# A change to a kernel

A Trainium2 kernel in raw Bass. Each change is traced through the code before it is run; then its result is given, and at the end why.

## The inputs

From the reference program:

~~~python
kernel_name = 'mk_flamingo_gated_d1_seqx_r4_5b9086'
~~~

The reference program's inputs, by name, type and shape:

~~~text
x: float32 [4, 512, 256]
ctx_1024: float32 [4, 512, 256]
g_xattn: float32 [1]
g_ffn: float32 [1]
L0_xattn_Wq: float32 [256, 256]
L0_xattn_bq: float32 [256]
L0_xattn_Wk: float32 [256, 256]
L0_xattn_bk: float32 [256]
L0_xattn_Wv: float32 [256, 256]
L0_xattn_bv: float32 [256]
L0_xattn_Wo: float32 [256, 256]
L0_xattn_bo: float32 [256]
L0_ffn_q_node_w: float32 [15, 256]
L0_ffn_q_node_b: float32 [15]
L0_ffn_q_w1: float32 [16, 256, 64]
L0_ffn_q_b1: float32 [16, 64]
L0_ffn_q_w2: float32 [16, 64, 256]
L0_ffn_q_b2: float32 [16, 256]
L0_ffn_k_node_w: float32 [15, 256]
L0_ffn_k_node_b: float32 [15]
L0_ffn_k_w1: float32 [16, 256, 64]
L0_ffn_k_b1: float32 [16, 64]
L0_ffn_k_w2: float32 [16, 64, 256]
L0_ffn_k_b2: float32 [16, 256]
L0_ffn_v_node_w: float32 [15, 256]
L0_ffn_v_node_b: float32 [15]
L0_ffn_v_w1: float32 [16, 256, 64]
L0_ffn_v_b1: float32 [16, 64]
L0_ffn_v_w2: float32 [16, 64, 256]
L0_ffn_v_b2: float32 [16, 256]
~~~

## The kernel

This version passes the check below. Parts that the changes do not touch are left out, as marked.

~~~python
import concourse.bass as bass
from concourse import mybir
from contextlib import ExitStack
F32 = mybir.dt.float32
BF16 = mybir.dt.bfloat16
I32 = mybir.dt.int32
ALU = mybir.AluOpType
ACT = mybir.ActivationFunctionType
AX = mybir.AxisListType
P = 128
B, S, D = 4, 512, 256
H, HD = 16, 16
TB = S // P
T = B * TB
KT = D // P
HG = 4
NG = H // HG
STRIP = 32
LEAVES, HID, DEPTH = 16, 64, 4
# ... lines 20 to 25 stand in the diff
K_PARTS = [0, 1, 2, 0, 1, 0]
ROWS = HD * len(Q_PARTS)
# ... lines 28 to 35 left out
MAX_BANKS, EXP_BANKS = 2, 3
PV_LAG = 3
def build(nc, x, ctxt, g_x, g_f, wq, bq, wk, bk, wv, bv, wo, bo, trees, out):
    xr = x.rearrange("b (t p) d -> b p t d", p=P)
# ... lines 40 to 46 stand in the diff
        def sb(name, shape, dt=F32):
            return stack.enter_context(nc.sbuf_tensor(name, shape, dt))
        def pb(name, shape, dt=F32):
            return stack.enter_context(nc.psum_tensor(name, shape, dt))
# ... lines 51 to 58 stand in the diff
        WKT = sb("WKT", [P, KT, D])
# ... lines 60 to 74 stand in the diff
        trib = sb("trib", [P, P], BF16)
        onesb = sb("onesb", [P, P], BF16)
        iota_row = sb("iota_row", [P, P])
        iota_part = sb("iota_part", [P, 1])
        iota_t = sb("iota_t", [P, T])
        bias = sb("bias", [P, 2, KT])
# ... lines 81 to 85 left out
        mv = sb("mv", [P, TB, 2])
        ve = sb("ve", [P, TB])
        y0 = sb("y0", [P, TB])
        nt = sb("nt", [P, 2, TB])
        MX = sb("MX", [P, 2, NG, TB, HG])
        MR = sb("MR", [P, 2, TB, H])
# ... lines 92 to 103 stand in the diff
        used = [0]
        def carve(region, cols, dt=F32):
            words = cols * (2 if dt == BF16 else 4) // 4
            used[0] += words
            part = region[:, used[0] - words:used[0]]
            return part if dt == F32 else part.bitcast(dt)
        vaf = VA[:, :, :, :, :].rearrange("p a t h c -> p (a t h c)")
        TS = T * SETS
        GO = carve(vaf, TS * NODES + 0, BF16).rearrange("p (n k) -> p n k", k=NODES)
        LV = [carve(vaf, TS * 2 ** d, BF16).rearrange("p (n k) -> p n k", k=2 ** d) for d in (1, 2, 3, 4)]
        CUM = [carve(vaf, TS * LEAVES, BF16) for _ in range(2)]
        RK = carve(vaf, TS * LEAVES)
        ONE16 = carve(vaf, LEAVES)
        TOT = carve(vaf, SETS * LEAVES)
        CEND = carve(vaf, SETS * LEAVES)
# ... lines 119 to 156 stand in the diff
        rd = sb("rd", [P, 2, 2])
        ps_exp = pb("ps_exp", [P, EXP_BANKS, 512])
        ps_max = pb("ps_max", [P, MAX_BANKS, 512])
        ps_pv = pb("ps_pv", [P, 512])
        ps_a = pb("ps_a", [P, 512])
        ps_d = pb("ps_d", [P, 512])
        def ps_y(i):
            return ps_a if i % 2 == 0 else ps_d
# ... lines 165 to 167 left out
        c_in = [sem(f"c_in{b}") for b in range(B)]
        w_in = [sem(f"w_in{n}") for n in range(4)]
        small_in = sem("small_in")
        node_in = sem("node_in")
# ... lines 172 to 175 left out
        a_full, a_free = sem("a_full"), sem("a_free")
        d_full, d_free = sem("d_full"), sem("d_free")
        xn_ready = sem("xn_ready")
        chain_dve, chain_act, chain_pool = sem("chain_dve"), sem("chain_act"), sem("chain_pool")
        parts_ready = sem("parts_ready")
        parts_out = [sem(f"parts_out{n}") for n in range(2)]
        qk_in = [sem(f"qk_in{n}") for n in range(2)]
        max_full, max_free = sem("max_full"), sem("max_free")
        mp_ready = sem("mp_ready")
        mt_in = [sem(f"mt_in{n}") for n in range(2)]
        exp_full, exp_free = sem("exp_full"), sem("exp_free")
        cut_done = sem("cut_done")
# ... lines 188 to 204 stand in the diff
        def front(b):
            return [("a", ("xt", b, 0)), ("d", ("xt", b, 1)), ("a", ("ct", b, 0)), ("d", ("ct", b, 1)),
# ... lines 207 to 220 left out
        turn = {}
# ... lines 222 to 227 left out
        scratch = dict(a=ps_a, d=ps_d)
        def claim(pe, what):
# ... lines 230 to 240 stand in the diff
            sp.dma_start(X[:, 2 * TB:3 * TB, :], xr[2]).then_inc(x_in[2], 16)
            sp.dma_start(X[:, 3 * TB:4 * TB, :], xr[3]).then_inc(x_in[3], 16)
            def bounce(b):
                for c in range(4):
                    sp.wait_ge(parts_ready, 4 * b + c + 1)
                    sp.dma_start(parts_dram[b, c // 2, :, P * (c % 2):P * (c % 2 + 1), :].rearrange("n p s -> p n s"),
                                 PARTS[:, c, :, :]).then_inc(parts_out[c // 2], 16)
                if b >= 2:
                    sp.wait_ge(exp_full, NU * NG * (b - 1))
                for s, used in enumerate((Q_PARTS, K_PARTS)):
                    sp.wait_ge(parts_out[s], 32 * (b + 1))
                    for g, n in enumerate(used):
                        sp.dma_start(QK[HD * g:HD * (g + 1), b % 2, s, :].rearrange("p (h s) -> p h s", h=H),
                                     parts_dram[b, s, n].rearrange("(h p) s -> p h s", p=HD)).then_inc(qk_in[b % 2], 16)
# ... lines 255 to 261 stand in the diff
                    sp.dma_start(QK[ROWS + n:ROWS + n + 1, b % 2, 0, :].rearrange("p (h s) -> p h s", h=H),
                                 MT[H * n:H * (n + 1), :]).then_inc(mt_in[b % 2], 16)
            load_ctx(1)
# ... lines 265 to 270 stand in the diff
                if b + 1 < B:
# ... lines 272 to 280 stand in the diff
                        sp.dma_start(W1[:, LEAVES * 2 * HID * s:LEAVES * 2 * HID * (s + 1)].rearrange("p (l n) -> p l n", l=LEAVES),
                                     trees[s][2].rearrange("l (p j) h -> p l (j h)", j=2)).then_inc(w1_in, 16)
            for s in range(SETS):
                if s == 0:
                    sp.wait_ge(exp_full, NU * NG * B)
                if s == 2:
                    sp.wait_ge(pv_done, TB * NG * B)
# ... lines 288 to 299 stand in the diff
            sp.wait_ge(out_done, 16 * T)
        @block.gpsimd
        def _(pool):
            links = 0
            def link(ins):
                nonlocal links
                links += 1
                ins.then_inc(chain_pool, 1)
                pool.wait_ge(chain_pool, links)
# ... lines 309 to 314 left out
            def small(dst, src):
                pool.dma_start(dst, src).then_inc(small_in, 16)
            small(gates[:, 0:1], g_x.to_broadcast([P, 1]))
            small(gates[:, 1:2], g_f.to_broadcast([P, 1]))
            small(bvb[:, :], bv.rearrange("(a d) -> a d", a=1).to_broadcast([P, D]))
            for s in range(SETS):
# ... lines 321 to 327 stand in the diff
                small(BO, bo.rearrange("(a p) -> p a", p=P))
# ... lines 329 to 360 left out
            def split(b):
# ... lines 362 to 370 stand in the diff
            split(1)
            for b in range(B):
                for hg in range(NG):
                    for j in range(TB):
                        last = max(u for u, (jj, _) in enumerate(EXP_UNITS) if jj == j)
                        pool.wait_ge(exp_free, NU * (NG * b + hg) + last + 1)
                        blk = PT[:, (NG * b + hg) % 2, :, START[j]:START[j] + P]
                        nc.gpsimd.affine_select(out=blk, in_=blk, compare_op=ALU.is_ge, fill=0.0, base=0,
                                                pattern=[[0, HG], [1, P]], channel_multiplier=-1).then_inc(cut_done, 1)
# ... lines 380 to 408 stand in the diff
            nc.scalar.activation(tg[:, :], gates[:, :], ACT.Tanh).then_inc(tanh_done, 1)
            def evac(what, dst, src, func=ACT.Copy, **kw):
                act.wait_ge(a_full, turn[what] + 1)
                nc.scalar.activation(dst, src, func, **kw).then_inc(a_free, 1)
            wide = ps_a[:, :].rearrange("p (a s) -> p a s", a=KT)
# ... lines 414 to 420 stand in the diff
                nc.scalar.activation(PARTS[:, c, 0, :], ps_a[:, :], ACT.Identity, bias=bias[:, s, 0:1],
                                     scale=QSCALE[s]).then_inc(a_free, 1)
            def evac_front(b):
                if b:
                    act.wait_ge(d_full, turn["k", b - 1, 1] + 1)
# ... lines 426 to 443 left out
            for b in range(B):
# ... lines 445 to 458 left out
                if b + 2 < B:
# ... lines 460 to 480 stand in the diff
                    if b:
                        act.wait_ge(s_full, TB * b)
                    for s in range(2):
                        act.wait_ge(ta_full, 2 * b + s + 1)
                        nc.scalar.activation(YT[s][:, 0, :], ps_exp[:, 0, :], ACT.Copy).then_inc(ta_free, 1)
# ... lines 486 to 498 left out
        def _(pe):
            pe.wait_ge(consts, 2)
            def transposes(what, srcs, idn=ident, dt=F32):
                ps = claim(pe, what)
                ps = ps[:, :] if dt == F32 else ps[:, :].bitcast(dt)
                at = 0
                for src in srcs:
                    k, m = src.shape[0], src.shape[1]
                    last = nc.tensor.transpose(ps[0:m, at:at + k], src, idn[0:k, 0:k])
                    at += k
                last.then_inc(filled[bank_of[what]], 1)
# ... lines 510 to 512 left out
            pe.wait_ge(wop_ready, 1)
# ... lines 514 to 529 stand in the diff
                        if m == 0:
                            pe.wait_ge(a_free, turn[what, b, 0] + 1)
                            pe.wait_ge(d_free, turn[what, b, 1] + 1)
# ... lines 533 to 548 left out
            def max_unit(b, n):
# ... lines 550 to 557 left out
                for a, h in enumerate(heads):
                    nc.tensor.matmul(ps[:, a, :], q_of(b, HG * hg + h, ROWS, P * i, P * (i + 1)),
                                     k_of(b, HG * hg + h, ROWS, 0, w), start=(a == 0), stop=False,
                                     skip_group_check=True)
# ... lines 562 to 595 left out
            def back_pe(b):
                pe.wait_ge(at_ready, NG * (b + 1))
                for u in range(2):
# ... lines 599 to 603 left out
                                                    start=(h == 0), stop=(h == NG - 1))
# ... lines 605 to 611 stand in the diff
                w = SETS * NODES
# ... lines 613 to 643 left out
            for half in range(2):
# ... lines 645 to 647 left out
                lo = w if half == 0 else 0
                nc.tensor.matmul(ps[:, lo:T // 2 * w], onesb[:, :],
                                 cum[:, T // 2 * w * half + lo - w:T // 2 * w * (half + 1) - w], start=False,
# ... lines 651 to 706 stand in the diff
                        pe.wait_ge(ta_free, 2 * b + 2)
# ... lines 708 to 722 left out
                    last.then_inc(p_full, 1)
# ... lines 724 to 736 stand in the diff
            links = 0
            def link(ins):
                nonlocal links
# ... lines 740 to 746 stand in the diff
                link(last)
                for t in range(TB):
                    last = nc.vector.bn_aggr(mv[:, t, :], stats[:, t, :])
                link(last)
                link(nc.vector.tensor_scalar(ve[:, :], mv[:, :, 1], EPS, None, ALU.add))
                link(nc.vector.tensor_scalar(y0[:, :].bitcast(I32), ve[:, :].bitcast(I32), 1, None,
                                             ALU.arith_shift_right))
                link(nc.vector.tensor_scalar(y0[:, :].bitcast(I32), y0[:, :].bitcast(I32), -1.0, float(0x5F3759DF),
                                             ALU.mult, ALU.add))
                for _ in range(4):
                    link(nc.vector.tensor_tensor(nt[:, 0, :], y0[:, :], y0[:, :], ALU.mult))
                    link(nc.vector.tensor_tensor(nt[:, 1, :], nt[:, 0, :], ve[:, :], ALU.mult))
# ... lines 759 to 777 stand in the diff
            def copy(dst, src):
                return lambda: nc.vector.tensor_copy(dst, src)
            wide = ps_d[:, :].rearrange("p (a s) -> p a s", a=KT)
            def evac_parts(what, c, s):
                dve.wait_ge(d_full, turn[what] + 1)
# ... lines 783 to 813 left out
            def split_max(b):
# ... lines 815 to 826 left out
                nc.vector.tensor_tensor(MP[:, :, 2, :], MR[:, 1, :, :], MP[:, :, 1, :],
                                        ALU.subtract).then_inc(mp_ready, 1)
            def normalise(b, hg):
                grp = NG * b + hg
# ... lines 831 to 839 stand in the diff
                for u in range(2):
                    evac(("o", b, u), lambda: nc.vector.scalar_tensor_tensor(
                        out=xb[:, 2 * u:2 * u + 2, :], in0=wide, scalar=tg[:, 0:1], in1=xb[:, 2 * u:2 * u + 2, :],
# ... lines 843 to 854 stand in the diff
                for t in range(TB):
# ... lines 856 to 858 left out
            nc.vector.tensor_scalar(bias[:, 0, :], bias[:, 0, :], QSCALE[0], None, ALU.mult).then_inc(bias_done, 1)
# ... lines 860 to 884 left out
            def fin_row(r):
                dve.wait_ge(o_full, r + 1)
# ... lines 887 to 893 stand in the diff
            link(nc.vector.tensor_scalar(LV[0][:, :, 0], GO[:, :, 0], -1.0, 1.0, ALU.mult, ALU.add))
# ... lines 895 to 900 left out
            src = sel
            for d in range(DEPTH):
                dst, m = CUM[d % 2], w * 2 ** d
# ... lines 904 to 909 left out
                src = dst
            dve.wait_ge(rank_full, 1)
            link(nc.vector.tensor_scalar(TOTI, ps_exp[:, 2, 0:w], P - 1.0, None, ALU.add))
            link(nc.vector.tensor_scalar(TOTI, TOTI, P.bit_length() - 1, None, ALU.arith_shift_right))
            link(nc.vector.tensor_copy(TOT, TOTI))
            for s in range(SETS):
                lo, hi = LEAVES * s, LEAVES * (s + 1)
                last = nc.vector.tensor_tensor_scan(CEND[:, lo:hi], ONE16, TOT[:, lo:hi], 0.0, ALU.mult, ALU.add)
            link(last)
            link(nc.vector.tensor_tensor(BEG, CEND, TOT, ALU.subtract))
            for half in range(2):
                last = nc.vector.scalar_tensor_tensor(
                    out=RK.rearrange("p (t n) -> p t n", t=T)[:, T // 2 * half:T // 2 * (half + 1), :],
                    in0=BEG.unsqueeze(1).to_broadcast([P, T // 2, w]), scalar=float(P),
                    in1=ps_exp[:, half, 0:T // 2 * w].rearrange("p (t n) -> p t n", n=w), op0=ALU.mult, op1=ALU.add)
# ... lines 925 to 946 stand in the diff
                    leq[:, s], CEND[:, LEAVES * s:LEAVES * (s + 1)].unsqueeze(1).to_broadcast([P, SLOTS, LEAVES]),
                    iota_row[:, 0:SLOTS].unsqueeze(2).to_broadcast([P, SLOTS, LEAVES]), ALU.is_le)
# ... lines 949 to 976 stand in the diff
                    if b:
                        dve.wait_ge(s_full, TB * b)
                    for s in range(2):
                        dve.wait_ge(td_full, 2 * b + s + 1)
                        nc.vector.tensor_copy(YT[s][:, 1, :], ps_exp[:, 1, :]).then_inc(td_free, 1)
# ... lines 982 to 998 left out
def XN2_TURN(b):
    return [4, 6, 7, 8][b]
# ... lines 1001 to 1003 left out
def kernel(**inputs):
# ... lines 1005 to 1010 left out
    for name in _INS:
        a = _np.ascontiguousarray(inputs[name])
        arrays[f"in_{name}_dram"] = a
        args.append(nc.dram_tensor(f"in_{name}_dram", a.shape, _mybir.dt.from_np(a.dtype), kind="ExternalInput").ap())
    out = nc.dram_tensor("out_dram", (B, S, D), _mybir.dt.float32, kind="ExternalOutput").ap()
    trees = [args[12 + 6 * s:18 + 6 * s] for s in range(SETS)]
# ... lines 1017 to 1019 left out
~~~

## The check

Each version is built for the chip and then run in the instruction-level simulator with its race detector on. The run must end, and the outputs must be finite and agree with the reference within bounds. A version can fail by a data race, a semaphore race, a deadlock, NaN or inf, wrong values, a read of memory that it has not written, or a refusal by the build. The simulator fills memory that was never written with NaN and refuses most reads of bytes that still belong to an earlier tile. The race detector takes semaphore waits and drains, with what follows from them, as order. Queue order serves between TensorE's matmuls and transposes, except in the row-tile case below; on another engine it does not order a compute instruction's write after an earlier compute instruction's read, whatever the distance. It also counts as data races, when nothing orders them, two engines on one PSUM bank and 32-partition quadrant, reads included; two matmuls from different row tiles of one tiling mode into one bank and quadrant; and two Pool instructions in which different Q7 cores both read or both write the same 16 partitions, the cores being counted from each operand's start partition. A wait on an engine's compute instruction covers its earlier compute instructions. Most reads of SBUF or PSUM bytes last written under another tensor's name are refused, padding included.

## Change 1, to the kernel above

~~~diff
--- before.py
+++ after.py
@@ -20,6 +20,12 @@
 NODES = LEAVES - 1
 SETS = 3
 SLOTS = B * S // P + LEAVES - 1
+NT = SETS * SLOTS
+PAIRS = (SLOTS + 1) // 2
+NP = SETS * PAIRS
+FILLS = -(-SLOTS * P // (B * S))
+GXR = 4
+YSR = 4
 EPS = 1e-5
 MASKED = -1e30
 Q_PARTS = [0, 0, 0, 1, 1, 2]
@@ -40,7 +46,7 @@
     cr = ctxt.rearrange("b (t p) d -> b p t d", p=P)
     outr = out.rearrange("b (t p) d -> b p t d", p=P)
     parts_dram = nc.dram_tensor("parts_dram", (B, 2, 3, D, S), BF16, kind="Internal").ap()
-    xs_dram = nc.dram_tensor("xs_dram", (B * S, D), F32, kind="Internal").ap()
+    xs_dram = [nc.dram_tensor(f"xs_dram{s}", (SLOTS * P, D), F32, kind="Internal").ap() for s in range(SETS)]
     ys_dram = [nc.dram_tensor(f"ys_dram{s}", (SLOTS * P, D), F32, kind="Internal").ap() for s in range(SETS)]
     stack = ExitStack()
     with stack:
@@ -51,8 +57,7 @@
         def sem(name):
             return stack.enter_context(nc.semaphore(name))
         X = sb("X", [P, T, D])
-        CX = sb("CX", [P, TB, D])
-        XN = sb("XN", [P, TB, D])
+        XS = sb("XS", [P, T, D])
         XT = sb("XT", [P, KT, S])
         CT = sb("CT", [P, KT, S])
         WQT = sb("WQT", [P, KT, D])
@@ -60,15 +65,13 @@
         WVT = sb("WVT", [P, KT, D])
         WOT = sb("WOT", [P, NG, D])
         NODET = sb("NODET", [P, KT, SETS * NODES])
-        B1T = sb("B1T", [HID, SETS * LEAVES])
+        B1T = sb("B1T", [2 * HID, SETS * LEAVES])
         Q32 = sb("Q32", [P, 4, S])
-        R1 = sb("R1", [P, 2, S])
         PARTS = sb("PARTS", [P, 4, 3, S], BF16)
         QK = sb("QK", [P, 2, 2, H * S], BF16)
         VA = sb("VA", [P, 2, TB, H, STRIP])
         PT = sb("PT", [P, 2, HG, SEEN])
         AT = sb("AT", [P, NG, S])
-        DEN = sb("DEN", [P, 2, S])
         ident = sb("ident", [P, P])
         identb = sb("identb", [P, P], BF16)
         maskb = sb("maskb", [P, P], BF16)
@@ -92,12 +95,15 @@
         MP = sb("MP", [P, TB, 3, H], BF16)
         MT = sb("MT", [3 * H, S], BF16)
         SC = sb("SC", [P, T, SETS * NODES])
+        POSI = sb("POSI", [P, T * SETS], I32)
+        LEAFI = MX[:, :, :, :, :].rearrange("p n g t h -> p (n g t h)").bitcast(I32)[:, 0:NT]
+        CX = [XS[:, TB * (B - 1):TB * B, :]] * (B - 1) + [Q32[:, 0:2, :].rearrange("p c (t d) -> p (c t) d", d=D)]
         pt0 = PT[:, 0, :, :].rearrange("p h s -> p (h s)")
         pt1 = PT[:, 1, :, :].rearrange("p h s -> p (h s)")
         RAW = [pt0[:, KT * D * n:KT * D * (n + 1)].rearrange("p (a d) -> p a d", a=KT) for n in range(4)]
         WOP = pt0[:, 4 * KT * D:4 * KT * D + KT * NG * HG * STRIP].rearrange("p (a h s c) -> p a h s c", a=KT, h=NG, s=HG)
         RAWN = pt1[0:SETS * NODES, 0:D]
-        RAWB1 = pt1[0:SETS * LEAVES, D:D + HID]
+        RAWB1 = pt1[0:SETS * LEAVES, D:D + 2 * HID]
         BO = pt1[:, 512:512 + KT]
         W1 = QK[:, 0, :, :].rearrange("p a n -> p (a n)").bitcast(F32)[:, 0:SETS * LEAVES * 2 * HID]
         W2 = [QK[:, 1, 0, :].bitcast(F32), QK[:, 1, 1, :].bitcast(F32), pt0[:, 0:LEAVES * D]]
@@ -119,38 +125,24 @@
         BEG = carve(vaf, SETS * LEAVES)
         POSF = carve(vaf, TS)
         TOTI = carve(vaf, SETS * LEAVES, I32)
-        TILEI = carve(vaf, TS, I32)
-        OFFI = carve(vaf, TS, I32)
-        TILEF = carve(vaf, TS)
-        OFFF = carve(vaf, TS)
-        IDXF = carve(vaf, SETS * 2 * SLOTS)
         LEAFF = carve(vaf, SETS * SLOTS)
-        assert used[0] <= vaf.shape[1]
+        assert used[0] <= vaf.shape[1] and SLOTS % 2
+        LEQ = Q32[:, 2:4, :].rearrange("p t d -> p (t d)")[:, 0:TS * SLOTS // 2].bitcast(BF16)
         used[0] = 0
-        cxf = CX[:, :, :].rearrange("p t d -> p (t d)")
-        POSI = carve(cxf, TS, I32)
-        IDX = carve(cxf, SETS * SLOTS, I32)
-        LEAFI = carve(cxf, SETS * SLOTS, I32)
-        OH = PARTS[:, :, :, :].rearrange("p c n s -> p (c n s)").rearrange("p (s t n) -> p s t n", s=SETS, t=T)
+        GX = carve(pt1, GXR * 2 * D).rearrange("p (n k d) -> p n k d", n=GXR, k=2)
+        GXT = carve(pt1, 2 * 2 * D).rearrange("p (n k a c) -> p n k a c", n=2, k=2, a=2)
+        W1S = carve(pt1, 2 * 2 * 2 * HID).rearrange("p (n k d) -> p n k d", n=2, k=2)
+        HT = carve(pt1, 2 * 2 * P).rearrange("p (n k d) -> p n k d", n=2, k=2)
+        assert used[0] <= pt1.shape[1]
         used[0] = 0
-        q32f = Q32[:, :, :].rearrange("p c s -> p (c s)")
-        RHS = carve(q32f, TS * 2 * SLOTS, BF16).rearrange("p (n a k) -> p n a k", a=2, k=SLOTS)
-        used[0] = 0
-        r1f = R1[:, :, :].rearrange("p c s -> p (c s)")
-        OHT = carve(r1f, TS * SLOTS, BF16).rearrange("p (n k) -> p n k", k=SLOTS)
-        LEQ = DEN[:, :, :].rearrange("p t d -> p (t d)")[:, 0:TS * SLOTS // 2].bitcast(BF16)
-        NT = SETS * SLOTS
-        used[0] = 0
-        GX = carve(pt1, 4 * D).rearrange("p (n d) -> p n d", n=4)
-        GXT = carve(pt1, 2 * D).rearrange("p (n a c) -> p n a c", n=2, a=2)
-        W1S = carve(pt1, 2 * 2 * HID).rearrange("p (n d) -> p n d", n=2)
-        HT = carve(pt1, 2 * P).rearrange("p (n d) -> p n d", n=2)
-        YS = carve(pt1, 4 * D).rearrange("p (n d) -> p n d", n=4)
-        YQK = vaf.rearrange("p (n a t d) -> p n a t d", n=2, a=2, t=TB)
-        YV = AT[:, :, :].rearrange("p g s -> p (g s)").rearrange("p (n t d) -> p n t d", n=2, t=TB)
+        partsf = PARTS[:, :, :, :].rearrange("p c n s -> p (c n s)").bitcast(F32)
+        YS = carve(partsf, YSR * 2 * D).rearrange("p (n k d) -> p n k d", n=YSR, k=2)
+        YQ = vaf.rearrange("p (t d) -> p t d", t=T)
+        YK = XS
+        YV = QK[:, 1, 0, :].bitcast(F32).rearrange("p (t d) -> p t d", t=T)
         YT = [XT, CT]
-        PR = R1
-        PRT = DEN
+        PR = Q32[:, 0:2, :]
+        PRT = Q32[:, 2:4, :]
         m2 = sb("m2", [P, 2])
         negm = sb("negm", [P, 2])
         esum = sb("esum", [P, 2])
@@ -188,17 +180,17 @@
         pv_done = sem("pv_done")
         at_ready = sem("at_ready")
         out_done = sem("out_done")
-        xs_out = [sem(f"xs_out{b}") for b in range(B)]
+        xs_out = [sem(f"xs_out{s}") for s in range(SETS)]
+        filled_in = sem("filled_in")
         w1_in = sem("w1_in")
         w2_in = [sem(f"w2_in{n}") for n in range(SETS)]
-        sel_ready, rank_full, rhs_ready, idx_full, idx_ready, leaf_ready = (
-            sem(n) for n in ("sel_ready", "rank_full", "rhs_ready", "idx_full", "idx_ready", "leaf_ready"))
-        gx_in = [sem(f"gx_in{n}") for n in range(4)]
+        sel_ready, rank_full, pos_ready, leaf_ready = (
+            sem(n) for n in ("sel_ready", "rank_full", "pos_ready", "leaf_ready"))
+        gx_in = [sem(f"gx_in{n}") for n in range(GXR)]
         xt_full, xt_free, h_full, w1_ready, ht_free, y_full, y_free = (
             sem(n) for n in ("xt_full", "xt_free", "h_full", "w1_ready", "ht_free", "y_full", "y_free"))
-        y_out = [sem(f"y_out{n}") for n in range(4)]
-        u_in = [sem(f"u_in{n}") for n in range(2)]
-        uv_in = [sem(f"uv_in{n}") for n in range(2)]
+        y_out = [sem(f"y_out{n}") for n in range(YSR)]
+        u_in = [[sem(f"u_in{s}{b}") for b in range(B)] for s in range(SETS)]
         ta_full, ta_free, td_full, td_free = (sem(n) for n in ("ta_full", "ta_free", "td_full", "td_free"))
         s_full, s_max, s_exp, p_full, p_free, o_full, out_ready = (
             sem(n) for n in ("s_full", "s_max", "s_exp", "p_full", "p_free", "o_full", "out_ready"))
@@ -230,11 +222,17 @@
             if turn[what]:
                 pe.wait_ge(emptied[bank_of[what]], turn[what])
             return scratch[bank_of[what]]
+        def slots(p):
+            first = SLOTS * (p // PAIRS) + 2 * (p % PAIRS)
+            return [first] if p % PAIRS == PAIRS - 1 else [first, first + 1]
+        def rows(p):
+            first = 2 * P * (p % PAIRS)
+            return slice(first, first + P * len(slots(p)))
         block = stack.enter_context(nc.Block())
         @block.sync
         def _(sp):
             sp.dma_start(X[:, 0:TB, :], xr[0]).then_inc(x_in[0], 16)
-            sp.dma_start(CX[:, :, :], cr[0]).then_inc(c_in[0], 16)
+            sp.dma_start(CX[0], cr[0]).then_inc(c_in[0], 16)
             for n, w in enumerate((wq, wk, wv, wo)):
                 sp.dma_start(RAW[n], w.rearrange("(a p) d -> p a d", p=P)).then_inc(w_in[n], 16)
             sp.dma_start(X[:, TB:2 * TB, :], xr[1]).then_inc(x_in[1], 16)
@@ -255,7 +253,9 @@
             def load_ctx(b):
                 sp.wait_ge(a_full, turn["ct", b - 1, 0] + 1)
                 sp.wait_ge(d_full, turn["ct", b - 1, 1] + 1)
-                sp.dma_start(CX[:, :, :], cr[b]).then_inc(c_in[b], 16)
+                if b == B - 1:
+                    sp.wait_ge(parts_ready, 4 * b)
+                sp.dma_start(CX[b], cr[b]).then_inc(c_in[b], 16)
             def load_minus_max(b):
                 sp.wait_ge(a_free, turn["m", b] + 1)
                 for n in range(3):
@@ -265,6 +265,11 @@
             bounce(0)
             bounce(1)
             load_minus_max(0)
+            for s in range(SETS):
+                for n in range(FILLS):
+                    lo, hi = B * S * n, min(B * S * (n + 1), SLOTS * P)
+                    sp.dma_start(xs_dram[s][lo:hi, :], x.rearrange("b s d -> (b s) d")[0:hi - lo, :]
+                                 ).then_inc(filled_in, 16)
             for b in range(B):
                 if b + 2 < B:
                     load_ctx(b + 2)
@@ -272,9 +277,6 @@
                     load_minus_max(b + 1)
                 if b + 2 < B:
                     bounce(b + 2)
-                sp.wait_ge(xn_ready, XN2_TURN(b))
-                sp.dma_start(xs_dram[S * b:S * (b + 1), :].rearrange("(t p) d -> p t d", p=P),
-                             XN[:, :, :]).then_inc(xs_out[b], 16)
                 if b == B - 2:
                     sp.wait_ge(exp_full, NU * NG * (B - 1))
                     for s in range(SETS):
@@ -288,12 +290,21 @@
                 sp.dma_start(W2[s][0:HID, :].rearrange("p (l d) -> p l d", l=LEAVES),
                              trees[s][4].rearrange("l h d -> h l d")).then_inc(w2_in[s], 16)
                 sp.dma_start(W2[s][HID:HID + 1, :], trees[s][5].rearrange("(a l) d -> a (l d)", a=1)).then_inc(w2_in[s], 16)
-            for b in range(B):
-                sp.wait_ge(xs_out[b], 16)
-            for i in range(NT):
-                sp.wait_ge(y_free, i + 1)
-                sp.dma_start(ys_dram[i // SLOTS][P * (i % SLOTS):P * (i % SLOTS + 1), :],
-                             YS[:, i % 4, :]).then_inc(y_out[i % 4], 16)
+            for i in range(NP + GXR + 1):
+                if i < NP:
+                    n = len(slots(i))
+                    sp.wait_ge(xs_out[i // PAIRS], 16 * T)
+                    if i >= GXR:
+                        sp.wait_ge(xt_full, i - GXR + 1)
+                    sp.dma_start(GX[:, i % GXR, 0:n, :],
+                                 xs_dram[i // PAIRS][rows(i), :].rearrange("(k p) d -> p k d", p=P)
+                                 ).then_inc(gx_in[i % GXR], 16)
+                r = i - GXR - 1
+                if r >= 0:
+                    n = len(slots(r))
+                    sp.wait_ge(y_free, r + 1)
+                    sp.dma_start(ys_dram[r // PAIRS][rows(r), :].rearrange("(k p) d -> p k d", p=P),
+                                 YS[:, r % YSR, 0:n, :]).then_inc(y_out[r % YSR], 16)
             for n in range(T):
                 sp.wait_ge(out_ready, n + 1)
                 sp.dma_start(outr[n // TB, :, n % TB, :], X[:, n, :]).then_inc(out_done, 16)
@@ -321,7 +332,9 @@
                 small(nbb[:, NODES * s:NODES * (s + 1)],
                       trees[s][1].rearrange("(a d) -> a d", a=1).to_broadcast([P, NODES]))
                 pool.dma_start(RAWN[NODES * s:NODES * (s + 1), :], trees[s][0]).then_inc(node_in, 16)
-                pool.dma_start(RAWB1[LEAVES * s:LEAVES * (s + 1), :], trees[s][3]).then_inc(node_in, 16)
+                for k in range(2):
+                    pool.dma_start(RAWB1[LEAVES * s:LEAVES * (s + 1), HID * k:HID * (k + 1)],
+                                   trees[s][3]).then_inc(node_in, 16)
             with nc.allow_non_contiguous_dma(reason="three vectors of 256 elements"):
                 small(bias[:, 0, :], bq.rearrange("(a p) -> p a", p=P))
                 small(bias[:, 1, :], bk.rearrange("(a p) -> p a", p=P))
@@ -362,9 +375,9 @@
                 for c in range(4):
                     bank, what = ("a", "d")[c % 2], (("q", "k")[c // 2], b, c % 2)
                     pool.wait_ge(emptied[bank], turn[what] + 1)
-                    link(nc.gpsimd.tensor_tensor(R1[:, c % 2, :], Q32[:, c, :], PARTS[:, c, 0, :], ALU.subtract))
-                    link(nc.gpsimd.tensor_copy(PARTS[:, c, 1, :], R1[:, c % 2, :]))
-                    nc.gpsimd.tensor_tensor(PARTS[:, c, 2, :], R1[:, c % 2, :], PARTS[:, c, 1, :],
+                    link(nc.gpsimd.tensor_tensor(Q32[:, c, :], Q32[:, c, :], PARTS[:, c, 0, :], ALU.subtract))
+                    link(nc.gpsimd.tensor_copy(PARTS[:, c, 1, :], Q32[:, c, :]))
+                    nc.gpsimd.tensor_tensor(PARTS[:, c, 2, :], Q32[:, c, :], PARTS[:, c, 1, :],
                                             ALU.subtract).then_inc(parts_ready, 1)
                     pool.wait_ge(parts_ready, 4 * b + c + 1)
             split(0)
@@ -380,29 +393,24 @@
                         pool.wait_ge(cut_done, TB * (NG * b + hg) + j + 1)
                 if b + 2 < B:
                     split(b + 2)
-            pool.wait_ge(idx_ready, 1)
-            for b in range(B):
-                pool.wait_ge(xs_out[b], 16)
-            for i in range(NT):
-                if i >= 4:
-                    pool.wait_ge(xt_full, i - 3)
-                nc.gpsimd.indirect_dma_start(
-                    out=GX[:, i % 4, :], out_offset=None, in_=xs_dram[:, :],
-                    in_offset=bass.IndirectOffsetOnAxis(ap=IDX[:, i:i + 1], axis=0)).then_inc(gx_in[i % 4], 16)
-            for n in range(4):
-                pool.wait_ge(y_out[n], 16 * len(range(n, NT, 4)))
-            for b in range(B):
-                if b >= 2:
-                    pool.wait_ge(s_full, TB * (b - 1))
-                    pool.wait_ge(o_full, TB * (b - 1))
-                for t in range(TB):
-                    for s in range(SETS):
-                        dst = YQK[:, b % 2, s, t, :] if s < 2 else YV[:, b % 2, t, :]
-                        c = (TB * b + t) * SETS + s
-                        nc.gpsimd.indirect_dma_start(
-                            out=dst, out_offset=None, in_=ys_dram[s][:, :],
-                            in_offset=bass.IndirectOffsetOnAxis(ap=POSI[:, c:c + 1], axis=0)).then_inc(
-                                (u_in if s < 2 else uv_in)[b % 2], 16)
+            pool.wait_ge(xn_ready, XN2_TURN(B - 1))
+            pool.wait_ge(filled_in, 16 * FILLS * SETS)
+            pool.wait_ge(pos_ready, 1)
+            for s in range(SETS):
+                for t in range(T):
+                    c = t * SETS + s
+                    nc.gpsimd.indirect_dma_start(
+                        out=xs_dram[s][:, :], out_offset=bass.IndirectOffsetOnAxis(ap=POSI[:, c:c + 1], axis=0),
+                        in_=XS[:, t, :], in_offset=None).then_inc(xs_out[s], 16)
+            for s in range(SETS):
+                for n in range(YSR):
+                    pool.wait_ge(y_out[n], 16 * len(range(n, PAIRS * (s + 1), YSR)))
+                for t in range(T):
+                    c = t * SETS + s
+                    nc.gpsimd.indirect_dma_start(
+                        out=(YQ, YK, YV)[s][:, t, :], out_offset=None, in_=ys_dram[s][:, :],
+                        in_offset=bass.IndirectOffsetOnAxis(ap=POSI[:, c:c + 1], axis=0)).then_inc(
+                            u_in[s][t // TB], 16)
         @block.scalar
         def _(act):
             act.wait_ge(small_in, 16 * SMALLS)
@@ -414,7 +422,7 @@
             evac(("w", 0), WQT[:, :, :], wide)
             evac(("w", 2), WVT[:, :, :], wide)
             evac(("wo", 1), WOT[:, 2:4, :], wide)
-            evac(("b1", 0), B1T[:, :], ps_a[0:HID, 0:SETS * LEAVES])
+            evac(("b1", 0), B1T[:, :], ps_a[:, 0:SETS * LEAVES])
             def evac_parts(what, c, s):
                 act.wait_ge(a_full, turn[what] + 1)
                 nc.scalar.activation(Q32[:, c, :], ps_a[:, :], ACT.Identity, bias=bias[:, s, 0:1], scale=QSCALE[s])
@@ -460,21 +468,25 @@
                     evac_front(b + 2)
                 evac(("x2t", b, 0), XT[:, 0, :], ps_a[:, :])
             act.wait_ge(leaf_ready, 1)
-            for i in range(NT + 1):
-                if i < NT:
+            for i in range(NP + 1):
+                if i < NP:
+                    n = len(slots(i))
                     act.wait_ge(xt_full, i + 1)
                     if i >= 2:
                         act.wait_ge(h_full, i - 1)
-                    nc.scalar.activation(GXT[:, i % 2, :, :], ps_exp[:, i % 2, 0:D].rearrange("p (a c) -> p a c", a=2),
-                                         ACT.Copy).then_inc(xt_free, 1)
+                    nc.scalar.activation(GXT[:, i % 2, 0:n, :, :].rearrange("p k a c -> p (k a c)"),
+                                         ps_exp[:, i % 2, 0:n * D], ACT.Copy).then_inc(xt_free, 1)
                 r = i - 1
                 if r >= 0:
-                    leaf = nc.scalar.value_load(LEAFI[0:1, r:r + 1], min_val=0, max_val=LEAVES - 1)
+                    leaf = [nc.scalar.value_load(LEAFI[0:1, j:j + 1], min_val=0, max_val=LEAVES - 1) for j in slots(r)]
                     act.wait_ge(h_full, r + 1)
                     if r >= 2:
                         act.wait_ge(y_full, r - 1)
-                    nc.scalar.activation(HT[0:HID, r % 2, :], ps_max[0:HID, r % 2, 0:P], ACT.Relu,
-                                         bias=B1T[:, bass.ds(leaf + LEAVES * (r // SLOTS), 1)]).then_inc(ht_free, 1)
+                    for k, j in enumerate(slots(r)):
+                        half = slice(HID * k, HID * (k + 1))
+                        last = nc.scalar.activation(HT[0:HID, r % 2, k, :], ps_max[half, r % 2, 0:P], ACT.Relu,
+                                                    bias=B1T[half, bass.ds(leaf[k] + LEAVES * (j // SLOTS), 1)])
+                    last.then_inc(ht_free, 1)
             for n in range(T + 1):
                 b = n // TB
                 if n < T and n % TB == 0:
@@ -514,16 +526,16 @@
             for n in range(2):
                 transposes(("wo", n), [WOP[:, a, h, :, :].rearrange("p s c -> p (s c)")
                                        for h in (2 * n, 2 * n + 1) for a in range(KT)])
-            pe.wait_ge(node_in, 96)
+            pe.wait_ge(node_in, 16 * 3 * SETS)
             transposes(("node", 0), [RAWN[:, P * k:P * (k + 1)] for k in range(KT)])
             transposes(("b1", 0), [RAWB1])
             def front_pe(b):
                 pe.wait_ge(xn_ready, XN1_TURN(b))
                 for k in range(KT):
-                    transposes(("xt", b, k), [XN[:, t, P * k:P * (k + 1)] for t in range(TB)])
+                    transposes(("xt", b, k), [XS[:, TB * b + t, P * k:P * (k + 1)] for t in range(TB)])
                 pe.wait_ge(c_in[b], 16)
                 for k in range(KT):
-                    transposes(("ct", b, k), [CX[:, t, P * k:P * (k + 1)] for t in range(TB)])
+                    transposes(("ct", b, k), [CX[b][:, t, P * k:P * (k + 1)] for t in range(TB)])
                 for s, (nm, wt, src, what) in enumerate((("q", WQT, XT, "xt"), ("k", WKT, CT, "ct"))):
                     for m in range(KT):
                         ps = claim(pe, (nm, b, m))
@@ -605,7 +617,7 @@
                     last.then_inc(d_full, 1)
                 pe.wait_ge(xn_ready, XN2_TURN(b))
                 for k in range(KT):
-                    transposes(("x2t", b, k), [XN[:, t, P * k:P * (k + 1)] for t in range(TB)])
+                    transposes(("x2t", b, k), [XS[:, TB * b + t, P * k:P * (k + 1)] for t in range(TB)])
                 ps = claim(pe, ("n", b, 0))
                 pe.wait_ge(a_free, turn["x2t", b, 0] + 1)
                 pe.wait_ge(d_free, turn["x2t", b, 1] + 1)
@@ -651,56 +663,58 @@
                                  stop=True, skip_group_check=True)
             nc.tensor.matmul(ps_exp[:, 2, 0:w], onesb[:, :], cum[:, w * (T - 1):w * T], start=True,
                              stop=True).then_inc(rank_full, 1)
-            pe.wait_ge(rhs_ready, 1)
-            for s in range(SETS):
-                for t in range(T):
-                    last = nc.tensor.matmul(ps_max[:, 0, 2 * SLOTS * s:2 * SLOTS * (s + 1)], OH[:, s, t, :],
-                                            RHS[:, SETS * t + s, :, :].rearrange("p a k -> p (a k)"),
-                                            start=(t == 0), stop=(t == T - 1), skip_group_check=True)
-            last.then_inc(idx_full, 1)
             pe.wait_ge(w1_in, 48)
             pe.wait_ge(leaf_ready, 1)
             leaf = {}
-            for i in range(NT + 2):
-                if i < NT:
-                    pe.wait_ge(gx_in[i % 4], 16 * (i // 4 + 1))
+            for i in range(NP + 2):
+                if i < NP:
+                    pe.wait_ge(gx_in[i % GXR], 16 * (i // GXR + 1))
                     if i >= 2:
                         pe.wait_ge(xt_free, i - 1)
-                    for a in range(2):
-                        last = nc.tensor.transpose(ps_exp[:, i % 2, P * a:P * (a + 1)], GX[:, i % 4, a:D:2], ident[:, :])
+                    for k in range(len(slots(i))):
+                        for a in range(2):
+                            last = nc.tensor.transpose(ps_exp[:, i % 2, D * k + P * a:D * k + P * (a + 1)],
+                                                       GX[:, i % GXR, k, a:D:2], ident[:, :])
                     last.then_inc(xt_full, 1)
                 r = i - 1
-                if 0 <= r < NT:
-                    leaf[r] = nc.tensor.value_load(LEAFI[0:1, r:r + 1], min_val=0, max_val=LEAVES - 1)
+                if 0 <= r < NP:
+                    leaf[r] = [nc.tensor.value_load(LEAFI[0:1, j:j + 1], min_val=0, max_val=LEAVES - 1) for j in slots(r)]
                     pe.wait_ge(xt_free, r + 1)
                     pe.wait_ge(w1_ready, r + 1)
                     if r >= 2:
                         pe.wait_ge(ht_free, r - 1)
                     for a in range(2):
-                        last = nc.tensor.matmul(ps_max[0:HID, r % 2, 0:P], W1S[:, r % 2, HID * a:HID * (a + 1)],
-                                                GXT[:, r % 2, a, :], start=(a == 0), stop=(a == 1))
+                        for k in range(len(slots(r))):
+                            last = nc.tensor.matmul(ps_max[HID * k:HID * (k + 1), r % 2, 0:P],
+                                                    W1S[:, r % 2, k, HID * a:HID * (a + 1)], GXT[:, r % 2, k, a, :],
+                                                    start=(a == 0), stop=(a == 1), skip_group_check=True)
                     last.then_inc(h_full, 1)
                 r = i - 2
-                if 0 <= r < NT:
-                    if r % SLOTS == 0:
-                        pe.wait_ge(w2_in[r // SLOTS], 32)
+                if 0 <= r < NP:
+                    for s in range(SETS):
+                        if SLOTS * s in slots(r):
+                            pe.wait_ge(w2_in[s], 32)
                     pe.wait_ge(ht_free, r + 1)
                     if r >= 2:
                         pe.wait_ge(y_free, r - 1)
-                    nc.tensor.matmul(ps_y(r)[:, 0:D], HT[0:HID + 1, r % 2, :],
-                                     W2[r // SLOTS][0:HID + 1, bass.ds(leaf.pop(r) * D, D)], start=True,
-                                     stop=True).then_inc(y_full, 1)
+                    for k, j in enumerate(slots(r)):
+                        last = nc.tensor.matmul(ps_y(r)[:, D * k:D * (k + 1)], HT[0:HID + 1, r % 2, k, :],
+                                                W2[j // SLOTS][0:HID + 1, bass.ds(leaf[r][k] * D, D)], start=True,
+                                                stop=True, skip_group_check=True)
+                    last.then_inc(y_full, 1)
+                    del leaf[r]
             for n in range(T + 2):
                 b = n // TB
                 if n < T and n % TB == 0:
-                    pe.wait_ge(u_in[b % 2], 16 * 2 * TB * (b // 2 + 1))
+                    for s in range(2):
+                        pe.wait_ge(u_in[s][b], 16 * TB)
                     for s in range(2):
                         for k in range(KT):
                             if 2 * b + s:
                                 pe.wait_ge((ta_free, td_free)[k], 2 * b + s)
                             for t in range(TB):
                                 last = nc.tensor.transpose(ps_exp[:, k, P * t:P * (t + 1)],
-                                                           YQK[:, b % 2, s, t, P * k:P * (k + 1)], ident[:, :])
+                                                           (YQ, YK)[s][:, TB * b + t, P * k:P * (k + 1)], ident[:, :])
                             last.then_inc((ta_full, td_full)[k], 1)
                 if n < T:
                     if n % TB == 0:
@@ -724,13 +738,13 @@
                 r = n - 2
                 if 0 <= r < T:
                     if r % TB == 0:
-                        pe.wait_ge(uv_in[r // TB % 2], 16 * TB * (r // TB // 2 + 1))
+                        pe.wait_ge(u_in[2][r // TB], 16 * TB)
                     pe.wait_ge(p_free, r + 1)
                     if r >= 2:
                         pe.wait_ge(out_ready, r - 1)
                     for k in range(TB):
                         last = nc.tensor.matmul(ps_y(r)[:, 0:D], PRT[:, r % 2, P * k:P * (k + 1)],
-                                                YV[:, r // TB % 2, k, :], start=(k == 0), stop=(k == TB - 1))
+                                                YV[:, r // TB * TB + k, :], start=(k == 0), stop=(k == TB - 1))
                     last.then_inc(o_full, 1)
         @block.vector
         def _(dve):
@@ -740,7 +754,7 @@
                 links += 1
                 ins.then_inc(chain_dve, 1)
                 dve.wait_ge(chain_dve, links)
-            def layernorm(src, in_ready):
+            def layernorm(src, dst, in_ready):
                 in_ready()
                 for t in range(TB):
                     last = nc.vector.bn_stats(stats[:, t, :], src[:, t, :])
@@ -759,19 +773,16 @@
                     link(nc.vector.tensor_scalar(nt[:, 0, :], nt[:, 1, :], -0.5, 1.5, ALU.mult, ALU.add))
                     link(nc.vector.tensor_tensor(y0[:, :], y0[:, :], nt[:, 0, :], ALU.mult))
                 for t in range(TB):
-                    last = nc.vector.tensor_scalar(XN[:, t, :], src[:, t, :], mv[:, t, 0:1], y0[:, t:t + 1],
+                    last = nc.vector.tensor_scalar(dst[:, t, :], src[:, t, :], mv[:, t, 0:1], y0[:, t:t + 1],
                                                    ALU.subtract, ALU.mult)
                 last.then_inc(xn_ready, 1)
             def norm_in(b):
                 def ready():
                     dve.wait_ge(x_in[b], 16)
-                    if b:
-                        prev = ("x2t", b - 3) if b >= 3 else ("xt", b - 1)
-                        dve.wait_ge(a_full, turn[(*prev, 0)] + 1)
-                        dve.wait_ge(d_full, turn[(*prev, 1)] + 1)
-                        if b >= 3:
-                            dve.wait_ge(xs_out[b - 3], 16)
-                layernorm(X[:, TB * b:TB * (b + 1), :], ready)
+                    if b == B - 1:
+                        dve.wait_ge(a_full, turn["ct", b - 1, 0] + 1)
+                        dve.wait_ge(d_full, turn["ct", b - 1, 1] + 1)
+                layernorm(X[:, TB * b:TB * (b + 1), :], XS[:, TB * b:TB * (b + 1), :], ready)
             def evac(what, fn):
                 dve.wait_ge(d_full, turn[what] + 1)
                 fn().then_inc(d_free, 1)
@@ -831,9 +842,9 @@
                 dve.wait_ge(pv_done, TB * (grp + 1))
                 if hg == 0 and b:
                     dve.wait_ge(d_full, turn["o", b - 1, 1] + 1)
-                link(nc.vector.stream_shuffle(DEN[:, 0, :], ps_pv[:, :], [HD + i % HD for i in range(STRIP)]))
-                link(nc.vector.reciprocal(DEN[:, 1, :], DEN[:, 0, :]))
-                nc.vector.tensor_tensor(AT[:, hg, :], ps_pv[:, :], DEN[:, 1, :], ALU.mult).then_inc(at_ready, 1)
+                link(nc.vector.stream_shuffle(AT[:, hg, :], ps_pv[:, :], [HD + i % HD for i in range(STRIP)]))
+                link(nc.vector.reciprocal(AT[:, hg, :], AT[:, hg, :]))
+                nc.vector.tensor_tensor(AT[:, hg, :], ps_pv[:, :], AT[:, hg, :], ALU.mult).then_inc(at_ready, 1)
             def evac_back(b):
                 dve.wait_ge(tanh_done, 1)
                 xb = X[:, TB * b:TB * (b + 1), :]
@@ -843,12 +854,7 @@
                         op0=ALU.mult, op1=ALU.add))
                 def ready():
                     dve.wait_ge(d_free, turn["o", b, 1] + 1)
-                    prev = ("xt", b + 2) if b + 2 < B else ("x2t", b - 1)
-                    dve.wait_ge(a_full, turn[(*prev, 0)] + 1)
-                    dve.wait_ge(d_full, turn[(*prev, 1)] + 1)
-                    if b + 2 >= B:
-                        dve.wait_ge(xs_out[b - 1], 16)
-                layernorm(xb, ready)
+                layernorm(xb, XS[:, TB * b:TB * (b + 1), :], ready)
                 evac(("x2t", b, 1), copy(XT[:, 1, :], ps_d[:, :]))
                 w = SETS * NODES
                 dve.wait_ge(d_full, turn["n", b, 0] + 1)
@@ -887,7 +893,7 @@
                 nc.vector.scalar_tensor_tensor(out=X[:, r, :], in0=ps_y(r)[:, 0:D], scalar=rd[:, r % 2, 1:2],
                                                in1=X[:, r, :], op0=ALU.mult, op1=ALU.add).then_inc(out_ready, 1)
             link(nc.vector.memset(ONE16, 1.0))
-            link(nc.vector.memset(HT[HID:HID + 1, :, :], 1.0))
+            link(nc.vector.memset(HT[HID:HID + 1, :, :, :], 1.0))
             go = SC[:, :, :].rearrange("p t n -> p (t n)")
             link(nc.vector.tensor_scalar(GO.rearrange("p n k -> p (n k)"), go, 0.0, None, ALU.is_ge))
             link(nc.vector.tensor_copy(LV[0][:, :, 1], GO[:, :, 0]))
@@ -925,22 +931,7 @@
             link(last)
             link(nc.vector.tensor_tensor(RK, RK, sel, ALU.mult))
             link(nc.vector.tensor_reduce(POSF, RK.rearrange("p (n k) -> p n k", k=LEAVES), AX.X, ALU.add))
-            link(nc.vector.tensor_copy(POSI, POSF))
-            nc.vector.tensor_scalar(TILEI, POSI, P.bit_length() - 1, None, ALU.arith_shift_right)
-            link(nc.vector.tensor_scalar(OFFI, POSI, P - 1, None, ALU.bitwise_and))
-            nc.vector.tensor_copy(TILEF, TILEI)
-            link(nc.vector.tensor_copy(OFFF, OFFI))
-            link(nc.vector.tensor_tensor(OHT, iota_row[:, 0:SLOTS].unsqueeze(1).to_broadcast([P, TS, SLOTS]),
-                                         TILEF.unsqueeze(2).to_broadcast([P, TS, SLOTS]), ALU.is_equal))
-            nc.vector.tensor_tensor(RHS.rearrange("p (t s) a k -> p t s a k", t=T)[:, :, :, 0, :].rearrange("p t s k -> p t s k"),
-                                    OHT.rearrange("p (t s) k -> p t s k", t=T),
-                                    iota_t[:, :].unsqueeze(2).unsqueeze(3).to_broadcast([P, T, SETS, SLOTS]), ALU.mult)
-            nc.vector.tensor_scalar(RHS[:, :, 1, :], OHT, iota_part[:, 0:1], None, ALU.mult)
-            offs = OFFF.rearrange("p (t s) -> p t s", t=T)
-            for s in range(SETS):
-                last = nc.vector.tensor_tensor(OH[:, s, :, :], iota_row[:, :].unsqueeze(1).to_broadcast([P, T, P]),
-                                               offs[:, :, s].unsqueeze(2).to_broadcast([P, T, P]), ALU.is_equal)
-            last.then_inc(rhs_ready, 1)
+            nc.vector.tensor_copy(POSI[:, :], POSF).then_inc(pos_ready, 1)
             leq = LEQ.rearrange("p (s n k) -> p s n k", s=SETS, n=SLOTS)
             for s in range(SETS):
                 last = nc.vector.tensor_tensor(
@@ -949,28 +940,26 @@
             link(last)
             link(nc.vector.tensor_reduce(LEAFF, LEQ.rearrange("p (n k) -> p n k", k=LEAVES), AX.X, ALU.add))
             nc.vector.tensor_scalar(LEAFI, LEAFF, LEAVES - 1.0, None, ALU.min).then_inc(leaf_ready, 1)
-            dve.wait_ge(idx_full, 1)
-            link(nc.vector.tensor_copy(IDXF, ps_max[:, 0, 0:SETS * 2 * SLOTS]))
-            idxf = IDXF.rearrange("p (s a k) -> p s a k", s=SETS, a=2)
-            nc.vector.scalar_tensor_tensor(out=IDX.rearrange("p (s k) -> p s k", s=SETS), in0=idxf[:, :, 0, :],
-                                           scalar=float(P), in1=idxf[:, :, 1, :], op0=ALU.mult,
-                                           op1=ALU.add).then_inc(idx_ready, 1)
             dve.wait_ge(leaf_ready, 1)
             dve.wait_ge(w1_in, 48)
-            for i in range(NT + 2):
-                if i < NT:
-                    leaf = nc.vector.value_load(LEAFI[0:1, i:i + 1], min_val=0, max_val=LEAVES - 1)
+            for i in range(NP + 2):
+                if i < NP:
+                    leaf = [nc.vector.value_load(LEAFI[0:1, j:j + 1], min_val=0, max_val=LEAVES - 1) for j in slots(i)]
                     if i >= 2:
                         dve.wait_ge(h_full, i - 1)
-                    nc.vector.tensor_copy(W1S[:, i % 2, :],
-                                          W1[:, bass.ds(leaf * (2 * HID) + LEAVES * 2 * HID * (i // SLOTS), 2 * HID)]
-                                          ).then_inc(w1_ready, 1)
+                    for k, j in enumerate(slots(i)):
+                        last = nc.vector.tensor_copy(
+                            W1S[:, i % 2, k, :],
+                            W1[:, bass.ds(leaf[k] * (2 * HID) + LEAVES * 2 * HID * (j // SLOTS), 2 * HID)])
+                    last.then_inc(w1_ready, 1)
                 r = i - 2
-                if 0 <= r < NT:
+                if 0 <= r < NP:
+                    n = len(slots(r))
                     dve.wait_ge(y_full, r + 1)
-                    if r >= 4:
-                        dve.wait_ge(y_out[r % 4], 16 * (r // 4))
-                    nc.vector.tensor_copy(YS[:, r % 4, :], ps_y(r)[:, 0:D]).then_inc(y_free, 1)
+                    if r >= YSR:
+                        dve.wait_ge(y_out[r % YSR], 16 * (r // YSR))
+                    nc.vector.tensor_copy(YS[:, r % YSR, 0:n, :].rearrange("p k d -> p (k d)"),
+                                          ps_y(r)[:, 0:n * D]).then_inc(y_free, 1)
             for n in range(T + 2):
                 b = n // TB
                 if n < T and n % TB == 0:
~~~

### Trace

1. Hunks in order.
- Constants: SLOTS = 2048/128+15 = 31, NT = 93, PAIRS = 16, NP = 48, FILLS = 2.
- DRAM: xs_dram becomes three tensors of 3968 rows.
- SBUF: CX, XN, R1 and DEN go; XS, POSI and a 128-partition B1T come. LEAFI moves to MX, CX to XS/Q32, YS to PARTS, YQ to VA, YK to XS, YV to QK, and PR/PRT/LEQ to Q32.
- Semaphores: xs_out per set, filled_in, pos_ready, u_in[s][b].
- SP: fills, GX loads, paired write-backs.
- Pool: in-place split, scatters, gathers.
- ACT, PE, DVE: slots in pairs, layernorm into XS, in-place denominator in AT; the one-hot inversion is removed.

2. Space. CX, XN, R1, DEN give back 4×4096 = 16384 B; XS takes 16384 and POSI 192, so growth is 192 B.
- With SEEN = 1280 inferred from START, X, XS 32768, XT/CT 8192, the W*T 6144, WOT 4096, NODET+B1T 576, Q32 8192, PARTS 12288, QK 65536, VA 16384, PT 40960 and AT 8192 make 203328.
- Constants ident to bias add 2176. An estimated 1376 covers bvb, nbb, gates and stats. mv to nt add 128, MX+MR 1024, MP 384, MT 1024, SC 2880, POSI 192, m2 to rd 128: 212640.
- About 212,800 B can be used, so it fits by about 200 B. The declarations behind 81–85 are unseen, so a small doubt stays.

3. Carves. GX 2048 + GXT 1024 + W1S 512 + HT 512 = 4096 words against pt1's 5120. YS takes 2048 of PARTS's 3072, after `used[0] = 0`. LEQ is 744 of 1024 words, and its 1488 bf16 equal 3·31·16. LEAFI needs 93 of MX's 128. YQ and YV are 4096 words each. All shapes agree.

4. CX in XS[12:16]. Does norm_in(3) overwrite context 2 too early? It waits for a_full and d_full of `("ct", 2, ·)`, after both transposes. XN2_TURN = [4, 6, 7, 8] puts that layernorm after back 0, whose old wait on ("xt", 2) shows front 2 comes earlier on PE, so no cycle appears.

CX[3] in Q32[:, 0:2]: the load waits `parts_ready, 4 * b` = 12, which is Pool's batch 2. bounce(2), earlier on SP, already needs 12. Batch 3's Q32 writes wait for q matmuls issued after the ct transposes. Closed.

5. In-place split. Pool now uses Q32[:, c, :] until the third operation, later than before. Could the next evacuation overwrite it? Lines 426–443, perhaps holding the wait, are left out. That next evacuation also rewrites PARTS[:, c, 0, :], still read by the same third-stage chain and the bounce. The printed lines show no overtaking.

6. Denominator in AT[:, hg]. Shuffle, reciprocal and multiply are linked. Old AT readers are covered by `dve.wait_ge(d_full, turn["o", b - 1, 1] + 1)`, which stands before the shuffle.

7. Removed XN waits. LN2 of batch b overwrites LN1's rows. DVE has already waited for "o", issued after the xt transposes on PE, so those reads are over.

8. Fill and scatter. Rows 0–2047 and 2048–3967 are filled, six DMAs; Pool waits xn_ready 8, then 16·2·3 = 96, the full total, and pos_ready. Every xs row is finite before the scatters.

Are the 16 scatters of one set a race? Nothing orders them. Each writes only the rows named by POSI, `P*BEG` plus a rank within the leaf, different for each token; the Trainium skill's DMA page asks for unique indices within one DMA, and they are unique across all sixteen. A detector going by real addresses sees disjoint rows; one counting the whole `xs_dram[s][:, :]` would object. The stated rule speaks of the same memory, so this remains a doubt.

9. SP pipeline. i = 0: wait xs_out[0] 256 = 16·T, load GX[0]. i = 4: xt_full 1, slot 0's transposes done. i = 5: also r = 0, y_free 1. i = 32: xs_out[2]. i = 52: r = 47. PE needs GX through r+2 before y of pair r; SP at r+5 has loaded it. DVE copy r needs write-back r−4, issued at SP trip r+1, which needs y and transposes of earlier pairs and the scatters behind xs_out, none of which waits for copy r. No cycle. rows(15) = 3840:3968, one slot, matching slots(15) = [30].

10. PE pair body. Transposes fill 4×128 = 512 words, one bank. The h matmuls go to partitions 0–63 and 64–127 of one bank; is the accumulation interleaved k inside a safe? The Trainium skill's PSUM page gives zero regions as bank × written quadrants, so the second start leaves the first group's bits alone. Both use all 128 rows, hence no different row tiles. The y matmuls share quadrants but each is a single start/stop on its own 256 columns; clearing bits leaves data. Slots: xt_free i−1, ht_free r−1, y_free r−1 all name the pair two before.

11. ACT relu reads ps_max[64:128], writes HT[0:64], with bias B1T[64:128]. Start partitions 64 and 0 with 64 lanes are quadrant starts. B1T is filled on 128 rows by the transpose of RAWB1 [48, 128], its two copies loaded under node_in: nine DMAs, 144 = `16 * 3 * SETS`. HT row 64 is set by the memset over all four axes.

12. Gathers. s = 0 waits y_out 64 each; each semaphore's DMAs are serialised by DVE's `y_out[r % YSR]` wait, so no later increment meets it. YQ in VA: LEAFF's last read precedes leaf_ready. YK in XS at s = 1: are the s = 2 scatters still reading XS? Pair 31's write-back is issued at SP trip 36, after the xs_out[2] wait at trip 32, so they are finished. YV overwrites W2[0] only after all pairs. u_in[s][b] counts 4 DMAs, 64.

13. Final phase. s = 0, 1 gathers no longer imply that all pairs are done. ps_exp is safe through xt_free 48 and ps_max through ht_free 48. The first o matmul into ps_a waits u_in[2][0], issued after every y_out, hence y_free 48. Left-out lines 708–722 hide p's bank.

14. Nothing traced fails. The riskiest new access is the YK gather over XS, closed by SP's xs_out[2] wait before pair 31's write-back. Remaining doubts are unordered scatters into one DRAM tensor, then the thin SBUF margin. A pass is the forecast.

Verdict before the run: it passes the check (chance of passing: 72 in 100).

### Result

The version passed the check. It also gave the right result on a Trainium2 chip.

## Why change 1 passed

A near version produced NaN or inf:

~~~text
NonfiniteError: xs_dram has 5888 nan elements, 8.984375%
~~~

From that version to this one (the hunks that bear on the fault; 8 others are left out):

~~~diff
--- before.py
+++ after.py
@@ -22,5 +22,7 @@
 SLOTS = B * S // P + LEAVES - 1
 NT = SETS * SLOTS
-NP = (NT + 1) // 2
+PAIRS = (SLOTS + 1) // 2
+NP = SETS * PAIRS
+FILLS = -(-SLOTS * P // (B * S))
 GXR = 4
 YSR = 4
@@ -180,4 +182,5 @@
         out_done = sem("out_done")
         xs_out = [sem(f"xs_out{s}") for s in range(SETS)]
+        filled_in = sem("filled_in")
         w1_in = sem("w1_in")
         w2_in = [sem(f"w2_in{n}") for n in range(SETS)]
@@ -259,4 +266,9 @@
             bounce(1)
             load_minus_max(0)
+            for s in range(SETS):
+                for n in range(FILLS):
+                    lo, hi = B * S * n, min(B * S * (n + 1), SLOTS * P)
+                    sp.dma_start(xs_dram[s][lo:hi, :], x.rearrange("b s d -> (b s) d")[0:hi - lo, :]
+                                 ).then_inc(filled_in, 16)
             for b in range(B):
                 if b + 2 < B:
@@ -383,4 +395,5 @@
                     split(b + 2)
             pool.wait_ge(xn_ready, XN2_TURN(B - 1))
+            pool.wait_ge(filled_in, 16 * FILLS * SETS)
             pool.wait_ge(pos_ready, 1)
             for s in range(SETS):
~~~

The weak place is padding. Each set has 31·128 = 3968 slot rows but only 2048 tokens, and the scatters write token rows only. The old kernel gathered through IDX from the fully written `xs_dram`; now SP loads whole slots, padding included. What keeps this right is the fill of `xs_dram[s][lo:hi, :]` from x: two DMAs per set, covering rows 0–2047 and 2048–3967. Pool then waits `pool.wait_ge(filled_in, 16 * FILLS * SETS)`, 96, the full total of six DMAs, so no fill can overwrite a scattered row. SP loads only after `xs_out[i // PAIRS]` reaches 256.

The near version had neither fill nor wait. Its message fits that: 5888 elements are 23 rows of 256, and 8.984375% makes the whole 65536 elements, which is one two-slot load of 256 rows. So a pair load read 23 rows that no scatter had written; which pair is not named. The deciding rule comes from the checker: memory never written holds NaN. The padding results would go only to ys rows that POSI never names, so harm on a chip from their absence is unlikely (not run). The message names `xs_dram` without a set number, so the near version probably used one shared tensor (its declaration is not printed); the message shows nothing against that layout.

The trace in hindsight. Step 8 decided it: six fills, 96, then the scatters, so "Every xs row is finite before the scatters". It did not say that padding rows are what need this, and step 14 named the YK gather as the riskiest access instead.

Step 5 is false in "still read by the same third-stage chain": `PARTS[:, c, 0, :]` is read by the first subtraction and by the bounce, while the third operation reads `PARTS[:, c, 1, :]`.

The pass settles the doubts about space and about unordered scatters to disjoint rows, as far as the check goes. Steps 2, 5 and 13 rested partly on left-out lines; step 2 also on an estimated 1376 bytes.

To carry over. When a gather of valid rows becomes a scatter followed by whole-block loads, check who writes the padding rows, and that the fill is waited for in full before the scatter.
